# A change to a kernel

A Trainium2 kernel in Tile for eight cores. Each change is traced through the code before it is run; then its result is given, and at the end why.

## The reference

~~~python
import numpy as np
import jax
import jax.numpy as jnp
def _softmax(x, axis=-1):
    return jax.nn.softmax(x, axis=axis)
def _gelu(x):
    return jax.nn.gelu(x, approximate=True)
def _silu(x):
    return jax.nn.silu(x)
def _sigmoid(x):
    return jax.nn.sigmoid(x)
def _layernorm(x, axis=-1, eps=1e-05):
    m = jnp.mean(x, axis=axis, keepdims=True)
    v = jnp.var(x, axis=axis, keepdims=True)
    return (x - m) / jnp.sqrt(v + eps)
def _scatter_add(tgt, idx, src, axis=0):
    return tgt.at[idx].add(src)
def _segment_sum(src, seg, n):
    return jax.ops.segment_sum(src, seg, n)
kernel_name = 'mk_seq_preln_d1_jaxref_r8_322291'
def setup_float32(seed: int=0):
    np.random.seed(seed)
    _w = jnp.asarray
    def _L0_attn_setup():
        import jax, jax.numpy as jnp
        import numpy as np
        D_MODEL = 128
        NUM_HEADS = 16
        D_K = D_MODEL // NUM_HEADS
        MAX_LEN = 128
        BATCH = 8
        SEQ = 128
        key = jax.random.key(0)
        ks = jax.random.split(key, 12)
        s = 0.02
        inp = {'x': jax.random.normal(ks[0], (BATCH, SEQ, D_MODEL), dtype=jnp.float32), 'Wq': jax.random.normal(ks[1], (D_MODEL, D_MODEL), dtype=jnp.float32) * s, 'bq': jnp.zeros((D_MODEL,), dtype=jnp.float32), 'Wk': jax.random.normal(ks[2], (D_MODEL, D_MODEL), dtype=jnp.float32) * s, 'bk': jnp.zeros((D_MODEL,), dtype=jnp.float32), 'Wv': jax.random.normal(ks[3], (D_MODEL, D_MODEL), dtype=jnp.float32) * s, 'bv': jnp.zeros((D_MODEL,), dtype=jnp.float32), 'Wo': jax.random.normal(ks[4], (D_MODEL, D_MODEL), dtype=jnp.float32) * s, 'bo': jnp.zeros((D_MODEL,), dtype=jnp.float32), 'relative_k': jax.random.normal(ks[5], (2 * MAX_LEN - 1, D_K), dtype=jnp.float32), 'relative_v': jax.random.normal(ks[6], (2 * MAX_LEN - 1, D_K), dtype=jnp.float32)}
        return inp
    _L0_attn_in = _L0_attn_setup()
    def _L0_ffn_setup():
        import jax, jax.numpy as jnp
        import numpy as np
        TOP_K = 2
        def gelu(x):
            return jax.nn.gelu(x, approximate=False)
        key = jax.random.key(0)
        ks = jax.random.split(key, 6)
        B, L, D, H, E, S = (4, 256, 128, 256, 8, 2)
        sd = 0.02
        return {'x': jax.random.normal(ks[0], (B, L, D), dtype=jnp.float32), 'router_w': jax.random.normal(ks[1], (D, E), dtype=jnp.float32) * sd, 'router_b': jnp.zeros((E,), dtype=jnp.float32), 'w1': jax.random.normal(ks[2], (E, D, H), dtype=jnp.float32) * sd, 'b1': jnp.zeros((E, H), dtype=jnp.float32), 'w2': jax.random.normal(ks[3], (E, H, D), dtype=jnp.float32) * sd, 'b2': jnp.zeros((E, D), dtype=jnp.float32), 'sw1': jax.random.normal(ks[4], (S, D, H), dtype=jnp.float32) * sd, 'sb1': jnp.zeros((S, H), dtype=jnp.float32), 'sw2': jax.random.normal(ks[5], (S, H, D), dtype=jnp.float32) * sd, 'sb2': jnp.zeros((S, D), dtype=jnp.float32)}
    _L0_ffn_in = _L0_ffn_setup()
    _d = {'L0_attn_x': _L0_attn_in['x'], 'L0_attn_Wq': _L0_attn_in['Wq'], 'L0_attn_bq': _L0_attn_in['bq'], 'L0_attn_Wk': _L0_attn_in['Wk'], 'L0_attn_bk': _L0_attn_in['bk'], 'L0_attn_Wv': _L0_attn_in['Wv'], 'L0_attn_bv': _L0_attn_in['bv'], 'L0_attn_Wo': _L0_attn_in['Wo'], 'L0_attn_bo': _L0_attn_in['bo'], 'L0_attn_relative_k': _L0_attn_in['relative_k'], 'L0_attn_relative_v': _L0_attn_in['relative_v'], 'L0_ffn_router_w': _L0_ffn_in['router_w'], 'L0_ffn_router_b': _L0_ffn_in['router_b'], 'L0_ffn_w1': _L0_ffn_in['w1'], 'L0_ffn_b1': _L0_ffn_in['b1'], 'L0_ffn_w2': _L0_ffn_in['w2'], 'L0_ffn_b2': _L0_ffn_in['b2'], 'L0_ffn_sw1': _L0_ffn_in['sw1'], 'L0_ffn_sb1': _L0_ffn_in['sb1'], 'L0_ffn_sw2': _L0_ffn_in['sw2'], 'L0_ffn_sb2': _L0_ffn_in['sb2']}
    _x0 = _d['L0_attn_x']
    _d['L0_attn_x'] = jax.random.normal(jax.random.fold_in(jax.random.key(0), 1), (16, 512, 128), dtype=_x0.dtype)
    del _x0
    return _d
def reference_float32(L0_attn_x, L0_attn_Wq, L0_attn_bq, L0_attn_Wk, L0_attn_bk, L0_attn_Wv, L0_attn_bv, L0_attn_Wo, L0_attn_bo, L0_attn_relative_k, L0_attn_relative_v, L0_ffn_router_w, L0_ffn_router_b, L0_ffn_w1, L0_ffn_b1, L0_ffn_w2, L0_ffn_b2, L0_ffn_sw1, L0_ffn_sb1, L0_ffn_sw2, L0_ffn_sb2):
    def _L0_attn_ref(x, Wq, bq, Wk, bk, Wv, bv, Wo, bo, relative_k, relative_v):
        import jax, jax.numpy as jnp
        import numpy as np
        D_MODEL = 128
        NUM_HEADS = 16
        D_K = D_MODEL // NUM_HEADS
        MAX_LEN = 128
        BATCH = 8
        SEQ = 128
        B, L, D = x.shape
        H, dk = (NUM_HEADS, D_K)
        Q = (x @ Wq.T + bq).reshape(B, L, H, dk).transpose(0, 2, 1, 3)
        K = (x @ Wk.T + bk).reshape(B, L, H, dk).transpose(0, 2, 1, 3)
        V = (x @ Wv.T + bv).reshape(B, L, H, dk).transpose(0, 2, 1, 3)
        rel_pos = jnp.arange(L)[None, :] - jnp.arange(L)[:, None] + (MAX_LEN - 1)
        rel_k = relative_k[rel_pos]
        rel_v = relative_v[rel_pos]
        scale = 1.0 / np.sqrt(dk).astype(np.float32)
        scores = jnp.einsum('bhld,bhrd->bhlr', Q, K) * scale
        scores = scores + jnp.einsum('bhld,lrd->bhlr', Q, rel_k)
        attn = jax.nn.softmax(scores, axis=-1)
        out = jnp.einsum('bhlr,bhrd->bhld', attn, V)
        out = out + jnp.einsum('bhlr,lrd->bhld', attn, rel_v)
        out = out.transpose(0, 2, 1, 3).reshape(B, L, D)
        return out @ Wo.T + bo
    def _L0_ffn_ref(x, router_w, router_b, w1, b1, w2, b2, sw1, sb1, sw2, sb2):
        import jax, jax.numpy as jnp
        import numpy as np
        TOP_K = 2
        def gelu(x):
            return jax.nn.gelu(x, approximate=False)
        B, L, D = x.shape
        E = router_b.shape[0]
        S = sw1.shape[0]
        xf = x.reshape(-1, D)
        sh = gelu(jnp.einsum('nd,sdh->snh', xf, sw1) + sb1[:, None, :])
        shared_out = (jnp.einsum('snh,shd->nd', sh, sw2) + sb2.sum(0)) / S
        gates = xf @ router_w + router_b
        topv, topi = jax.lax.top_k(gates, TOP_K)
        probs = jax.nn.softmax(topv, axis=-1)
        comb = jnp.einsum('nke,nk->ne', jax.nn.one_hot(topi, E, dtype=xf.dtype), probs)
        h = gelu(jnp.einsum('nd,edh->enh', xf, w1) + b1[:, None, :])
        y = jnp.einsum('enh,ehd->end', h, w2) + b2[:, None, :]
        moe_out = jnp.einsum('ne,end->nd', comb, y)
        return (shared_out + moe_out).reshape(B, L, D)
    x = L0_attn_x
    x = x + _L0_attn_ref(_layernorm(x, axis=-1), L0_attn_Wq, L0_attn_bq, L0_attn_Wk, L0_attn_bk, L0_attn_Wv, L0_attn_bv, L0_attn_Wo, L0_attn_bo, L0_attn_relative_k, L0_attn_relative_v)
    x = x + _L0_ffn_ref(_layernorm(x, axis=-1), L0_ffn_router_w, L0_ffn_router_b, L0_ffn_w1, L0_ffn_b1, L0_ffn_w2, L0_ffn_b2, L0_ffn_sw1, L0_ffn_sb1, L0_ffn_sw2, L0_ffn_sb2)
    return x
_drawn_inputs = setup_float32
def setup_float32(seed=0):
    import zlib
    import numpy as np
    out = dict(_drawn_inputs(seed))
    spreads = {'L0_attn_bq': (0.0, 0.703),
     'L0_attn_bk': (0.0, 0.8),
     'L0_attn_bv': (0.0, 0.358),
     'L0_attn_bo': (0.0, 0.1),
     'L0_ffn_router_b': (0.0, 0.1),
     'L0_ffn_b1': (0.0, 0.688),
     'L0_ffn_b2': (0.0, 0.1),
     'L0_ffn_sb1': (0.0, 0.689),
     'L0_ffn_sb2': (0.0, 0.1)}
    factors = {'L0_attn_Wk': 8.0, 'L0_attn_Wv': 8.0}
    for name, (base, spread) in spreads.items():
        noise = np.random.default_rng([zlib.crc32(name.encode()), seed]).standard_normal(out[name].shape)
        drawn = base * np.exp(spread * noise) if base else spread * noise
        out[name] = jnp.asarray(drawn.astype(out[name].dtype))
    for name, factor in factors.items():
        out[name] = (out[name] * factor).astype(out[name].dtype)
    return out
def setup_inputs():
    return {k: jnp.asarray(v).astype(jnp.bfloat16) for k, v in setup_float32(0).items()}
def reference(**inputs):
    out = reference_float32(**{k: v.astype(jnp.float32) for k, v in inputs.items()})
    return jax.tree.map(lambda v: v.astype(jnp.bfloat16), out)
~~~

## The kernel

This version passes the check below. Parts that the changes do not touch are left out, as marked.

~~~python
import math
import concourse.bass as bass
from concourse import mybir
from concourse.masks import make_identity
BF = mybir.dt.bfloat16
F32 = mybir.dt.float32
ACT = mybir.ActivationFunctionType
ALU = mybir.AluOpType
AX = mybir.AxisListType
ENG = mybir.EngineType
OFF = 505
UW = 1024
# ... lines 13 to 18 left out
def kernel(tc, ins, outs):
    nc = tc.nc
    PE, DVE, SC, PL, SP = nc.tensor, nc.vector, nc.scalar, nc.gpsimd, nc.sync
    out = outs[0]
    x = ins["L0_attn_x"]
# ... lines 24 to 26 left out
    es = ExitStack()
    with es:
        cst = es.enter_context(tc.sbuf_pool(name="cst", bufs=1))
        dram = es.enter_context(tc.tile_pool(name="dram", bufs=1, space=bass.MemoryType.DRAM))
        apool = es.enter_context(tc.sbuf_pool(name="apool", bufs=8))
        fes = ExitStack()
        fr = fes.enter_context(tc.sbuf_pool(name="fr", bufs=1))
        es.enter_context(tc.manual_schedule(engines={ENG.PE, ENG.Activation, ENG.DVE, ENG.Pool}))
        def mm(o, l, r, start, stop=True):
            return PE.matmul(o, l, r, start=start, stop=stop, skip_group_check=True)
        rk, rv = ins["L0_attn_relative_k"], ins["L0_attn_relative_v"]
# ... lines 38 to 44 stand in the diff
        for hf in range(2):
# ... lines 46 to 57 stand in the diff
        DVE.memset(ones[:], 1.0)
        warm = cst.tile([128, 8], F32, name="warm")
        SC.activation(warm[:], ones[:], ACT.Exp)
        neghalf = cst.tile([128, 8], F32, name="neghalf")
        DVE.memset(neghalf[:], -0.5)
        euler = cst.tile([128, 8], F32, name="euler")
        DVE.memset(euler[:], math.e)
        ident = cst.tile([128, 128], BF, name="ident")
        make_identity(nc, ident[:])
        for c in range(2):
            DVE.memset(QL[:, c].rearrange("p l k b i -> p (l k b i)"), 0.0)
        wbase = 6 - 2 * q
        early = cst.tile([128, 4], BF, name="early")
        ql0 = QL[:, 0].rearrange("p l k b i -> p (l k b i)")
        DVE.tensor_copy(early[:, 0:1], ql0[:, bass.ds(wbase, 1)])
        DVE.tensor_copy(early[:, 1:2], ql0[:, bass.ds(q, 1)])
        extv = dram.tile([1024, 9], BF, name="extv")
        PL.dma_start(out=extv[0:129, 0:8], in_=rv[0:1, :].broadcast_to([129, 8]))
        PL.dma_start(out=extv[129:384, 0:8], in_=rv[:, :])
        PL.dma_start(out=extv[384:639, 0:8], in_=rv[:, :])
        PL.dma_start(out=extv[639:1024, 0:8], in_=rv[254:255, :].broadcast_to([385, 8]))
        PL.dma_start(out=extv[:, 8:9].rearrange("(p s) o -> p s o", p=128), in_=ones[:].unsqueeze(2))
        wbase = 6 - 2 * q
        maskh = cst.tile([128, 8], F32, name="maskh")
        DVE.tensor_reduce(maskh[:], ident[:].rearrange("p (f k d) -> p k f d", f=2, k=8), AX.XY, ALU.add)
        maskg = cst.tile([128, 4], F32, name="maskg")
        DVE.tensor_reduce(maskg[:], ident[:].rearrange("p (j g d) -> p g j d", j=4, g=4), AX.XY, ALU.add)
        selb = cst.tile([128, 8, 128], BF, name="selb")
        def build_selb():
            idv = ident[:].rearrange("p (f b k) -> p b f k", f=2, b=8)
            for b in range(8):
                PL.tensor_copy(selb[:, b, :].rearrange("p (m d) -> p m d", d=8).rearrange("p (f k) d -> p f k d", f=2),
                               idv[:, b].unsqueeze(3).broadcast_to([128, 2, 8, 8]))
        psS = es.enter_context(tc.psum_pool(name="psS", bufs=3))
        psA = es.enter_context(tc.psum_pool(name="psA", bufs=1))
        def ps2(dt=F32, n=1024):
            return psS.tile([128, n], dt, name="S")
        flip = [0]
        def ps1(dt=F32):
            flip[0] ^= 1
            return psA.tile([128, 512 if dt is F32 else 1024], dt, name="av" if flip[0] else "ar")
        wT = cst.tile([128, 4, 128], BF, name="wT")
        wc = fr.tile([128, 3, 128], BF, name="wc")
# ... lines 101 to 106 stand in the diff
        KT2 = cst.tile([128, 2, 8, 128], BF, name="KT2")
        V = cst.tile([128, 4, 8, 128], BF, name="V")
        xnTo = fr.tile([128, 4, 8, 16, 2], BF, name="xnTo")
        Qall = fr.tile([128, 4, 8, 32], BF, name="Qall")
        Qli = fr.tile([128, 3, 8, 8, 4], BF, name="Qli")
        Qd = dram.tile([3, 128, 256], BF, name="Qd")
        Qx = cst.tile([128, 8, 8, 128], BF, name="Qx")
# ... lines 114 to 116 left out
        def center(i):
            SC.activation(wj[:], wnat[:, i, :], ACT.Copy, scale=-1.0 / 128, accum_out=wnm[:, i:i + 1])
            SC.activation(wc[:, i, :], wnat[:, i, :], ACT.Identity, bias=wnm[:, i:i + 1])
        def bn(c, lo, hi):
            for i in range(lo, hi):
                DVE.bn_stats(stt[:, c, i, :], xt[:, c, i, :])
        def variance(pool, st, v, n, shape):
# ... lines 124 to 127 left out
            DVE.scalar_tensor_tensor(sv[:], st[(*at, 2)], 128e-5, st[(*at, 5)], ALU.add, ALU.add)
            DVE.scalar_tensor_tensor(d[:], d[:], 0.25, d[:], ALU.mult, ALU.mult)
            DVE.scalar_tensor_tensor(v, sv[:], 1.0 / 128, d[:], ALU.mult, ALU.add)
        def chunk_var(c, lo=0, hi=8):
            variance(fr, stt[:, c, lo:hi], var1[:, c, lo:hi], f"a{c}{lo}", [hi - lo])
            PL.tensor_tensor(rstd1[:, c, lo:hi], var1[:, c, lo:hi], neghalf[:, lo:hi], ALU.pow)
# ... lines 134 to 144 left out
        def own(c):
            DVE.tensor_copy(xnTo[:, c].unsqueeze(3), xnT[:, c].rearrange("p (b i q e) -> p b i q e", b=8, i=16, q=4)[:, :, :, bass.ds(q, 1), :])
        def qproj(c):
            p = ps1()
            mm(p[:, 0:256], wT[:, 1, :], xnTo[:, c].rearrange("p b i e -> p (b i e)"), True)
            DVE.tensor_scalar(Qall[:, c].rearrange("p b l -> p (b l)"), p[:, 0:256], bcol[:, 0:1], None, ALU.add)
        def kproj(c, hf, ev):
            p = ps1()
            mm(p[:, 0:512], wT[:, 0, :], xnT[:, c, 512 * hf:512 * hf + 512], True)
            ev(KT[:, c, 4 * hf:4 * hf + 4, :].rearrange("p b r -> p (b r)"), p[:, 0:512])
        def kt2(c):
            DVE.tensor_scalar(KT2[:, c - 2].rearrange("p b r -> p (b r)"), KT[:, c].rearrange("p b r -> p (b r)"), bcol[:, 1:2], None, ALU.add)
        def qx(eng, c, lo, hi):
            for k in range(lo, hi):
                if eng is SC:
                    SC.activation(Qx[:, k, :, 32 * c:32 * c + 32], Qall[:, c], ACT.Copy, scale=maskh[:, k:k + 1])
                else:
                    eng.tensor_scalar(Qx[:, k, :, 32 * c:32 * c + 32], Qall[:, c], maskh[:, k:k + 1], None, ALU.mult)
        def rowpos(l):
            return 16 * (l // 2) + 8 * (1 - l % 2)
        def ql(c):
            PL.tensor_copy(Qli[:, c - 1], Qall[:, c].rearrange("p b (i l) -> p l b i", l=8))
            SP.dma_start(out=Qd[c - 1], in_=Qli[:, c - 1].rearrange("p l b i -> p (l b i)"))
            qv = Qd[c - 1].rearrange("(f k d) (l m) -> f l d k m", f=2, k=8, l=8)
            for l in range(8):
                for f in range(2):
                    SP.dma_start(out=QL[64 * f + rowpos(l):64 * f + rowpos(l) + 8, c - 1, l].rearrange("p k b i -> p k (b i)"), in_=qv[f, l])
        def chunk_v(c, hf):
# ... lines 173 to 180 stand in the diff
        extkr = fr.tile([128, 2, 16, 8], BF, name="extkr")
        kd = dram.tile([8, 1024], BF, name="kd")
        DVE.tensor_copy(extkr[:, 0], rkn[:, 0, :].unsqueeze(1).broadcast_to([128, 16, 8]))
        DVE.tensor_copy(extkr[0:127, 1], rkn[0:127, 1, :].unsqueeze(1).broadcast_to([127, 16, 8]))
        cp = DVE.tensor_copy
        prk = ps1(BF)
        PE.transpose(prk[:, 0:128], extkr[:, 0].rearrange("p h d -> p (h d)"), ident[:])
# ... lines 188 to 193 stand in the diff
        chunk_var(0, 4, 8)
        DVE.tensor_copy(RkW[:, 384:639], prk[:, 0:255])
# ... lines 196 to 209 stand in the diff
        trans(0, 1, SC.copy)
        bn(1, 0, 3)
        DVE.tensor_copy(bcol[:, 1:2], RkW[:, 638:639])
# ... lines 213 to 244 stand in the diff
        rbb = cst.tile([128, 8], BF, name="rbb")
        b1n = cst.tile([20, 128], BF, name="b1n")
        b2n = cst.tile([10, 128], BF, name="b2n")
        SP.dma_start(out=b1n[0:4, :], in_=ins["L0_ffn_sb1"].rearrange("e (c h) -> (e c) h", c=2))
        SP.dma_start(out=b1n[4:20, :], in_=ins["L0_ffn_b1"].rearrange("e (c h) -> (e c) h", c=2))
        SP.dma_start(out=b2n[0:8, :], in_=ins["L0_ffn_b2"][:, :])
        SP.dma_start(out=b2n[8:10, :], in_=ins["L0_ffn_sb2"][:, :])
        def ffn_loads():
            SP.dma_start(out=w1[:, 0:2, :], in_=ins["L0_ffn_sw1"].rearrange("e d h -> d e h"))
            SP.dma_start(out=w2[:, 0:2], in_=ins["L0_ffn_sw2"].rearrange("e (c h) d -> h e c d", c=2))
            SP.dma_start(out=w1[:, 2:10, :], in_=ins["L0_ffn_w1"].rearrange("e d h -> d e h"))
            SP.dma_start(out=w2[:, 2:10], in_=ins["L0_ffn_w2"].rearrange("e (c h) d -> h e c d", c=2))
            SP.dma_start(out=rw[:], in_=ins["L0_ffn_router_w"][:, :])
            SP.dma_start(out=rbb[:], in_=row("L0_ffn_router_b").broadcast_to([128, 8]))
        xres = cst.tile([128, 4, 2, 128], F32, name="xres")
        ocs = [cst.tile([128, 8, 32], F32, name=f"oc{i}") for i in range(2)]
        ocn = cst.tile([128, 4, 2, 8, 16], BF, name="ocn")
        R = cst.tile([128, 128], F32, name="R")
        Rb = cst.tile([128, 128], BF, name="Rb")
        orel = cst.tile([128, 8, 32], BF, name="orel")
        OT = cst.tile([32, 8, 2, 8, 8], BF, name="OT")
        Ats = {}
        AVt = {}
        def pair(lb, c, s):
# ... lines 269 to 275 left out
            S = psS.tile([128, 2, 512], F32, name="S")
# ... lines 277 to 290 left out
            elif not skip:
                for g in range(2):
                    I = li0 // 8 + g
                    u0 = 128 * c - 32 * I + OFF
                    for f in range(2):
                        lo = 64 * f
                        mm(S[:, f, 256 * g:256 * g + 256], RkS[lo:lo + 64, u0:u0 + 128],
                           QL[lo:lo + 64, I // 4 - 1, :, :, 4 * bq:4 * bq + 4, I % 4].rearrange("p l k b -> p l b k"), False)
            SC.activation(A[:, 16 * lh:16 * lh + 16, :].rearrange("p l (f b m) -> p f l b m", f=2, b=2)[:, :, :, bq, :],
                          S[:].rearrange("p f (l m) -> p f l m", l=16), ACT.Exp)
        def av_part(lb, bq, c, alt=False):
            if c == 0:
                AVt[bq] = psS.tile([128, 4, 32, 4], F32, name="S") if alt else psA.tile([128, 4, 32, 4], F32, name="av")
            av = AVt[bq]
            A = Ats[(lb, c)][:].rearrange("p l (f b k) -> p f b l k", f=2, b=8)
            for b4 in range(4):
                b = 4 * bq + b4
                for j in range(4):
                    mm(av[32 * j:32 * j + 32, b4], V[:, c, b, 32 * j:32 * j + 32],
                       A[:, j // 2, b, :, 4 * (j % 2):4 * (j % 2) + 4], b4 == 0 and c == 0)
            if c == 3:
                o = ocs[lb % 2][:, 4 * bq:4 * bq + 4, :]
                DVE.tensor_scalar(o, av[:, :, :, 0], maskg[:, 0:1], None, ALU.mult)
                for g in range(1, 4):
                    DVE.scalar_tensor_tensor(o, av[:, :, :, g], maskg[:, g:g + 1], o, ALU.mult, ALU.add)
        def ar_part(lb, c, h):
            if c == 0 and h == 0:
                AVt["ar"] = psA.tile([128, 32, 9], F32, name="ar")
            ar = AVt["ar"]
            for l in range(16 * h, 16 * h + 16):
                kk = 128 * c - lstat(32 * lb + l) + OFF
                mm(ar[:, l, :], Ats[(lb, c)][:, l, :], RV[:, kk, :], l == 0 and c == 0)
            if c == 3 and h == 1:
                sl = slice(32 * lb, 32 * lb + 32)
                DVE.reciprocal(R[:, sl], ar[:, :, 8])
# ... lines 326 to 333 stand in the diff
            for f in range(2):
                DVE.tensor_copy(OT[:, :, f].rearrange("p b k d -> p d b k"), t1[:, :, f])
# ... lines 336 to 342 stand in the diff
            for b in range(8):
                PE.transpose(rel[:, 32 * b:32 * b + 32], OT[:, b].rearrange("p f k d -> p (f k d)"), ident[0:32, 0:32])
# ... lines 345 to 364 stand in the diff
            scale_x(PL, c, 6, 8)
        b1T = cst.tile([128, 20], F32, name="b1T")
        def bias1():
            p = ps1(BF)
            PE.transpose(p[:, 0:20], b1n[:], ident[0:20, 0:20])
            DVE.tensor_copy(b1T[:], p[:, 0:20])
        L = {}
# ... lines 372 to 377 stand in the diff
                              ("pr", [2, 8], F32), ("dif", [8], F32), ("vd", [8], F32), ("vs", [8], F32)):
                L[n] = lt.tile([128, *sh], dt, name=n)
            L["cT"] = lt.tile([10, 1024], BF, name="cT")
            PL.memset(L["cT"][:], 0.5)
            L["osb"] = [lt.tile([128, 2, 2, 128], BF, name=f"osb{i}") for i in range(2)]
# ... lines 383 to 389 stand in the diff
            t = slice(2 * lb, 2 * lb + 2)
            for e in range(2):
                DVE.bn_stats(st2[:, 2 * lb + e, :], x1[:, lb, e, :])
            DVE.tensor_tensor(d[:, t], st2[:, t, 1], st2[:, t, 4], ALU.subtract)
            DVE.scalar_tensor_tensor(sv[:, t], st2[:, t, 2], 128e-5, st2[:, t, 5], ALU.add, ALU.add)
            DVE.scalar_tensor_tensor(d[:, t], d[:, t], 0.25, d[:, t], ALU.mult, ALU.mult)
            DVE.scalar_tensor_tensor(v2[:, t], sv[:, t], 1.0 / 128, d[:, t], ALU.mult, ALU.add)
            PL.tensor_tensor(v2[:, t], v2[:, t], neghalf[:, 0:2], ALU.pow)
            DVE.tensor_tensor(m2[:, t], st2[:, t, 1], st2[:, t, 4], ALU.add)
            DVE.tensor_scalar_mul(m2[:, t], m2[:, t], 0.5)
        def post2d(lb):
            x1, xn2, v2, m2 = L["x1"], L["xn2"], L["v2"], L["m2"]
            for e in range(2):
# ... lines 403 to 416 stand in the diff
            for e in range(2):
                DVE.max(m8[:, 2 * lb + e, :], g[:, 2 * lb + e, :])
            DVE.tensor_tensor(dif[:, t], m8[:, t, 1], m8[:, t, 0], ALU.subtract)
            PL.tensor_tensor(dif[:, t], euler[:, 0:2], dif[:, t], ALU.pow)
        def post4d(lb):
            g, m8, dif, pr, sel, comb, combb = L["g"], L["m8"], L["dif"], L["pr"], L["sel"], L["comb"], L["combb"]
            t = slice(2 * lb, 2 * lb + 2)
            bc = [128, 2, 8]
            DVE.tensor_scalar(pr[:, 0, t], dif[:, t], 1.0, None, ALU.add)
            DVE.tensor_tensor(sel[:, t], g[:, t], m8[:, t, 0:1].broadcast_to(bc), ALU.is_ge)
            DVE.reciprocal(pr[:, 0, t], pr[:, 0, t])
            DVE.tensor_tensor(comb[:, t], g[:, t], m8[:, t, 1:2].broadcast_to(bc), ALU.is_ge)
            DVE.tensor_tensor(pr[:, 1, t], pr[:, 0, t], dif[:, t], ALU.mult)
            DVE.tensor_tensor(pr[:, 0, t], pr[:, 0, t], pr[:, 1, t], ALU.subtract)
            DVE.tensor_tensor(comb[:, t], comb[:, t], pr[:, 1, t].unsqueeze(2).broadcast_to(bc), ALU.mult)
            DVE.tensor_tensor(sel[:, t], sel[:, t], pr[:, 0, t].unsqueeze(2).broadcast_to(bc), ALU.mult)
# ... lines 433 to 439 stand in the diff
        hs = {}
        def ffn_h(hf, e):
            p = psS.tile([128, 2, 512], F32, name="S")
            h = L["hpool"].tile([128, 2, 512], BF, name="h")
            for c in range(2):
                mm(p[:, c, :], w1[:, e, 128 * c:128 * c + 128], L["xn2T"][:, 4 * hf:4 * hf + 4, :].rearrange("p t d -> p (t d)"), True)
            for c in range(2):
                SC.activation(h[:, c, :], p[:, c, :], ACT.Gelu, bias=b1T[:, 2 * e + c:2 * e + c + 1])
            hs[(hf, e)] = h
        ys = {}
        def ffn_y(hf, e):
            h = hs.pop((hf, e))
            x1, comb = L["x1"], L["comb"]
            if e != 1:
                ys[0] = psA.tile([128, 512], F32, name="av" if e % 2 == 0 else "ar")
            y = ys[0]
            for t in range(4):
                for c in range(2):
                    mm(y[:, 128 * t:128 * t + 128], h[:, c, 128 * t:128 * t + 128], w2[:, e, c, :], t == 0 and c == 0 and e != 1)
                if e == 1:
                    tt = 4 * hf + t
                    mm(y[:, 128 * t:128 * t + 128], L["cT"][:, 128 * tt:128 * tt + 128], b2n[:], False)
# ... lines 462 to 468 stand in the diff
                    DVE.scalar_tensor_tensor(o, y[:, 128 * t:128 * t + 128], comb[:, 4 * hf + t, e - 2:e - 1], ai, ALU.mult, ALU.add)
        ov = out.rearrange("(h b) (hf lb i q e) d -> hf h lb b i q (e d)", h=2, hf=2, lb=2, q=4, e=2)
        def gather(hf):
            every, osb = L["every"][hf], L["osb"][hf]
            with tc.collective(replica_groups=[list(range(8))], shared_outs=[every[:]], sems=1) as cc:
                (recv,) = cc.sems
                cc.remote_dma_broadcast_einops(every[:], osb[:].rearrange("p b e d -> p (b e d)"), remote_sem=recv, repeat="R p f -> S p R f")
                cc.wait_inc(recv, 16, acquire=[every[:]])
            for h in range(2):
                for lb in range(2):
                    SP.dma_start(out=ov[hf, h, lb], in_=every[:, 4 * h:4 * h + 4, 256 * lb:256 * lb + 256])
        def av(lb, bq, *cs):
            for c in cs:
                av_part(lb, bq, c)
        def ar(lb, *us):
            for u in us:
                ar_part(lb, u // 2, u % 2)
# ... lines 486 to 547 stand in the diff
        def P(lb, j):
            for n in (2 * j, 2 * j + 1):
                if lb < 3:
                    pair(lb, n // 4, n % 4)
# ... lines 552 to 564 stand in the diff
        P(1, 4)
        av(0, 1, 2, 3)
        P(1, 5)
        ar(0, 2, 3)
        P(1, 6)
        ar(0, 4, 5)
        P(1, 7)
        ar(0, 6, 7)
        open_late()
        P(2, 0)
# ... lines 575 to 630 stand in the diff
        av(3, 1, 3)
# ... lines 632 to 675 stand in the diff
~~~

## The check

Each version is built for the chip and then run in the instruction-level simulator with its race detector on. The run must end, and the outputs must be finite and agree with the reference within bounds. A version can fail by a data race, a semaphore race, a deadlock, NaN or inf, wrong values, a read of memory that it has not written, or a refusal by the build. The simulator fills memory that was never written with NaN and refuses most reads of bytes that still belong to an earlier tile. Tile gives a tile its slot at its first write; tiles of one tag take their slots in the order in which the code first writes them, while other ready work may be reordered; a deadlock over slots is found when the kernel is built.

## Change 1, to the kernel above

~~~diff
--- before.py
+++ after.py
@@ -38,7 +38,7 @@
         xt = fr.tile([128, 4, 8, 128], BF, name="xt")
         xv = x.rearrange("b (c p) d -> c p b d", p=128)
         wnat = fr.tile([128, 4, 128], BF, name="wnat")
-        brow = cst.tile([1, 128], BF, name="brow")
+        brow = cst.tile([2, 128], BF, name="brow")
         rkn = fr.tile([128, 2, 8], BF, name="rkn")
         def row(n):
             return ins[n].rearrange("(o d) -> o d", o=1)
@@ -46,12 +46,13 @@
             SP.dma_start(out=xt[:, 0, 4 * hf:4 * hf + 4], in_=xv[0, :, 4 * hf:4 * hf + 4])
         SC.dma_start(out=rkn[:, 0, :], in_=rk[0:128, :])
         SC.dma_start(out=rkn[0:127, 1, :], in_=rk[128:255, :])
+        SC.dma_start(out=wnat[:, 2, :], in_=ins["L0_attn_Wv"][:, :])
         SP.dma_start(out=wnat[:, 0, :], in_=ins["L0_attn_Wk"][:, :])
         SP.dma_start(out=wnat[:, 1, :], in_=ins["L0_attn_Wq"][:, :])
         SP.dma_start(out=brow[0:1, :], in_=row("L0_attn_bq"))
+        SP.dma_start(out=brow[1:2, :], in_=row("L0_attn_bv"))
         for c in range(1, 4):
             SP.dma_start(out=xt[:, c], in_=xv[c])
-        SP.dma_start(out=wnat[:, 2, :], in_=ins["L0_attn_Wv"][:, :])
         SP.dma_start(out=wnat[:, 3, :], in_=ins["L0_attn_Wo"][:, :])
         QL = cst.tile([128, 3, 8, 8, 8, 4], BF, name="QL")
         ones = cst.tile([128, 8], BF, name="ones")
@@ -101,6 +102,8 @@
         wnm = fr.tile([128, 3], F32, name="wnm")
         wj = fr.tile([128, 128], BF, name="wj")
         bcol = cst.tile([128, 2], F32, name="bcol")
+        bvt = cst.tile([128, 128], BF, name="bvt")
+        bob2 = cst.tile([128, 128], F32, name="bob2")
         xn = fr.tile([128, 4, 8, 128], BF, name="xn")
         xnT = fr.tile([128, 4, 1024], BF, name="xnT")
         KT = cst.tile([128, 4, 8, 128], BF, name="KT")
@@ -173,8 +176,7 @@
             p = ps1()
             for i in range(4):
                 mm(p[:, 128 * i:128 * i + 128], xnT[:, c, 512 * hf + 128 * i:512 * hf + 128 * i + 128], wT[:, 2, :], i == 0)
-            DVE.tensor_tensor(V[:, c, 4 * hf:4 * hf + 4, :], p[:, 0:512].rearrange("p (t d) -> p t d", d=128),
-                              bvb[:].unsqueeze(1).broadcast_to([128, 4, 128]), ALU.add)
+            DVE.tensor_copy(V[:, c, 4 * hf:4 * hf + 4, :].rearrange("p t d -> p (t d)"), p[:, 0:512])
         RkW = fr.tile([128, 1024], BF, name="RkW")
         RkT = cst.tile([128, 1024], BF, name="RkT")
         RkS = cst.tile([128, 1024], BF, name="RkS")
@@ -188,6 +190,7 @@
         PE.transpose(prk[:, 128:255], extkr[0:127, 1].rearrange("p h d -> p (h d)"), ident[0:127, 0:127])
         center(0)
         center(1)
+        center(2)
         bn(0, 0, 4)
         chunk_var(0, 0, 4)
         bn(0, 4, 8)
@@ -196,14 +199,16 @@
         PL.tensor_copy(RkW[:, 129:384], RkW[:, 384:639])
         PL.tensor_copy(RkW[:, 0:129], RkW[:, 384:385].broadcast_to([128, 129]))
         PL.tensor_copy(RkW[:, 639:1024], RkW[:, 638:639].broadcast_to([128, 385]))
+        PL.tensor_copy(RkT[:, 0:1018], RkW[:, bass.ds(wbase, 1018)])
         pw = ps1(BF)
         for i in range(2):
             PE.transpose(pw[:, 128 * i:128 * i + 128], wc[:, i, :], ident[:])
-        PE.transpose(pw[:, 256:257], brow[:], ident[0:1, 0:1])
+        PE.transpose(pw[:, 256:258], brow[:], ident[0:2, 0:2])
         scale_x(DVE, 0, 0, 4)
         DVE.tensor_scalar(wT[:, 0, :], pw[:, 0:128], SCALE, None, ALU.mult)
         DVE.tensor_copy(wT[:, 1, :], pw[:, 128:256])
         DVE.tensor_copy(bcol[:, 0:1], pw[:, 256:257])
+        DVE.tensor_copy(bvt[:], pw[:, 257:258].broadcast_to([128, 128]))
         scale_x(DVE, 0, 4, 6)
         scale_x(SC, 0, 6, 8)
         trans(0, 0, cp)
@@ -213,32 +218,29 @@
         own(0)
         kproj(0, 0, SC.copy)
         qproj(0)
-        DVE.tensor_copy(RkT[:, 0:1018], RkW[:, bass.ds(wbase, 1018)])
-        qx(DVE, 0, 0, 5)
+        qx(DVE, 0, 0, 4)
         qx(SC, 0, 5, 8)
+        qx(PL, 0, 4, 5)
         kproj(0, 1, SC.copy)
         bn(1, 3, 8)
         chunk_var(1)
-        PL.memset(QL[:, 2].rearrange("p l k b i -> p (l k b i)"), 0.0)
         SP.dma_start(out=kd[:, :], in_=RkW[0:8, :])
         for lh in range(4):
             ksrc = kd[:, bass.ds(wbase + (24 - 8 * lh), 993)]
             for f in range(2):
                 SP.dma_start(out=RkS[64 * f + 16 * lh:64 * f + 16 * lh + 16, 25:1017],
                              in_=bass.AP(ksrc.tensor, ksrc.offset, [[1, 2], [1024, 8], [1, 992]]))
-        bvb = cst.tile([128, 128], BF, name="bvb")
-        SP.dma_start(out=bvb[:], in_=row("L0_attn_bv").broadcast_to([128, 128]))
         RV = cst.tile([128, KW, 9], BF, name="RV")
+        bob = cst.tile([128, 128], BF, name="bob")
+        SP.dma_start(out=bob[:], in_=row("L0_attn_bo").broadcast_to([128, 128]))
         vsrc = extv[bass.ds(wbase, KW + 127), :]
         SP.dma_start(out=RV[:].rearrange("p k d -> p (k d)"), in_=bass.AP(vsrc.tensor, vsrc.offset, [[9, 128], [1, KW * 9]]))
         def late_loads():
-            bob = cst.tile([128, 128], BF, name="bob")
-            SP.dma_start(out=bob[:], in_=row("L0_attn_bo").broadcast_to([128, 128]))
             xo = fr.tile([128, 4, 256], BF, name="xo")
             xov = x.rearrange("b (lb i q e) d -> lb b i q (e d)", lb=4, q=4, e=2)
             for lb in range(4):
                 SP.dma_start(out=xo[:, lb, :].rearrange("p (o f) -> p o f", o=1), in_=xov[lb][:, :, bass.ds(q, 1), :])
-            return bob, xo
+            return xo
         w1 = cst.tile([128, 10, 256], BF, name="w1")
         w2 = cst.tile([128, 10, 2, 128], BF, name="w2")
         rw = cst.tile([128, 8], BF, name="rw")
@@ -326,8 +328,15 @@
                 DVE.tensor_tensor(orel[:].rearrange("p d l -> p l d"), ar[:, :, 0:8],
                                   R[:, sl].unsqueeze(2).broadcast_to([128, 32, 8]), ALU.mult)
                 DVE.tensor_copy(Rb[:, sl], R[:, sl])
+        chain = {"n": 0}
+        def cps(dt):
+            if "S" not in chain:
+                return psS.tile([128, 1024 if dt is F32 else 2048], dt, name="S")
+            chain["n"] ^= 1
+            p = chain["S"][:, chain["n"]]
+            return p if dt is F32 else p.bitcast(BF)
         def t1_part(lb, alt=False):
-            t1 = (psS.tile([128, 2048], BF, name="S")[0:32, 0:1024].rearrange("p (d f b k) -> p d f b k", d=8, f=2, b=8) if alt
+            t1 = (cps(BF)[0:32, 0:1024].rearrange("p (d f b k) -> p d f b k", d=8, f=2, b=8) if alt
                   else psA.tile([32, 8, 2, 8, 8], BF, name="ar"))
             for d in range(8):
                 PE.transpose(t1[:, d].rearrange("p f b k -> p (f b k)"), orel[:, d, :], ident[:])
@@ -336,7 +345,7 @@
         def t2_part(lb, alt=False):
             sl = slice(32 * lb, 32 * lb + 32)
             oc = ocs[lb % 2]
-            t2 = psS.tile([128, 1024], F32, name="S") if alt else psA.tile([128, 512], F32, name="ar")
+            t2 = cps(F32) if alt else psA.tile([128, 512], F32, name="ar")
             rel = t2[:, 256:384].bitcast(BF)
             for b in range(8):
                 mm(t2[:, 32 * b:32 * b + 32], selb[:, b, :], Rb[:, sl], b == 0)
@@ -345,20 +354,21 @@
             DVE.tensor_tensor(oc[:], oc[:], t2[:, 0:256].rearrange("p (b l) -> p b l", b=8), ALU.mult)
             DVE.tensor_tensor(ocn[:, lb].rearrange("p e b i -> p b i e"), oc[:].rearrange("p b (i e) -> p b i e", e=2),
                               rel.rearrange("p (b i e) -> p b i e", b=8, e=2), ALU.add)
-        def vproj(c):
-            chunk_v(c, 0)
-            chunk_v(c, 1)
         def wv2():
             p = ps1(BF)
             PE.transpose(p[:, 0:128], wc[:, 2, :], ident[:])
             PE.transpose(p[:, 128:256], wnat[:, 3, :], ident[:])
             DVE.tensor_copy(wT[:, 2:4, :].rearrange("p a b -> p (a b)"), p[:, 0:256])
+        def out_bias():
+            p = ps1()
+            mm(p[:, 0:128], bvt[:], wT[:, 3, :], True)
+            DVE.tensor_tensor(bob2[:], p[:, 0:128], bob[:], ALU.add)
         hold = {}
         def xo_load():
-            hold["bob"], hold["xo"] = late_loads()
+            hold["xo"] = late_loads()
         def residual():
             PL.tensor_tensor(xres[:], hold["xo"][:].rearrange("p b (e d) -> p b e d", e=2),
-                             hold["bob"][:].unsqueeze(1).unsqueeze(1).broadcast_to([128, 4, 2, 128]), ALU.add)
+                             bob2[:].unsqueeze(1).unsqueeze(1).broadcast_to([128, 4, 2, 128]), ALU.add)
             PL.tensor_scalar(w2[:, 0:2], w2[:, 0:2], 0.5, None, ALU.mult)
         def norm_x(c):
             scale_x(DVE, c, 0, 6)
@@ -372,6 +382,7 @@
         def open_late():
             fes.close()
             lt = es.enter_context(tc.sbuf_pool(name="lt", bufs=1, reuse_waits="tile"))
+            L["tpool"] = es.enter_context(tc.sbuf_pool(name="tpool", bufs=3, reuse_waits="tile"))
             L["hpool"] = es.enter_context(tc.sbuf_pool(name="hpool", bufs=7, reuse_waits="tile"))
             for n, sh, dt in (("x1", [4, 2, 128], F32), ("xn2", [8, 128], BF), ("xn2T", [8, 128], BF), ("comb", [8, 8], F32), ("combb", [8, 8], BF),
                               ("st2", [8, 6], F32), ("v2", [8], F32), ("m2", [8], F32), ("g", [8, 8], F32), ("m8", [8, 8], F32), ("sel", [8, 8], F32),
@@ -383,7 +394,7 @@
             L["every"] = [lt.tile([128, 8, 512], BF, name=f"every{i}") for i in range(2)]
         def post1(lb):
             x1, st2, v2, m2, d, sv = L["x1"], L["st2"], L["v2"], L["m2"], L["vd"], L["vs"]
-            p = ps2()
+            p = cps(F32)
             for e in range(2):
                 mm(p[:, 128 * e:128 * e + 128], ocn[:, lb, e].rearrange("p b i -> p (b i)"), wT[:, 3, :], e == 0)
             DVE.tensor_tensor(x1[:, lb], p[:, 0:256].rearrange("p (e d) -> p e d", e=2), xres[:, lb], ALU.add)
@@ -403,14 +414,14 @@
                 i = 2 * lb + e
                 DVE.tensor_scalar(xn2[:, i, :], x1[:, lb, e, :], m2[:, i:i + 1], v2[:, i:i + 1], ALU.subtract, ALU.mult)
         def post2t(lb):
-            p = ps2(BF, 2048)
+            p = cps(BF)
             for e in range(2):
                 PE.transpose(p[:, 128 * e:128 * e + 128], L["xn2"][:, 2 * lb + e, :], ident[:])
             DVE.tensor_copy(L["xn2T"][:, 2 * lb:2 * lb + 2, :].rearrange("p t d -> p (t d)"), p[:, 0:256])
         def post3(lb):
             g, m8, dif = L["g"], L["m8"], L["dif"]
             t = slice(2 * lb, 2 * lb + 2)
-            p = ps2()
+            p = cps(F32)
             for e in range(2):
                 mm(p[:, 8 * e:8 * e + 8], L["xn2T"][:, 2 * lb + e, :], rw[:], e == 0)
             DVE.tensor_tensor(g[:, t], p[:, 0:16].rearrange("p (t e) -> p t e", t=2), rbb[:].unsqueeze(1).broadcast_to([128, 2, 8]), ALU.add)
@@ -433,7 +444,7 @@
             DVE.tensor_tensor(comb[:, t], comb[:, t], sel[:, t], ALU.add)
             DVE.tensor_copy(combb[:, t], comb[:, t])
         def post4t(lb):
-            p = ps2(BF, 2048)
+            p = cps(BF)
             for e in range(2):
                 PE.transpose(p[0:8, 128 * e:128 * e + 128], L["combb"][:, 2 * lb + e, :], ident[:])
             DVE.tensor_copy(L["cT"][0:8, 256 * lb:256 * lb + 256], p[0:8, 0:256])
@@ -462,7 +473,12 @@
             a = x1[:, 2 * hf:2 * hf + 2]
             if e == 1:
                 DVE.tensor_tensor(a, a, y[:].rearrange("p (b e d) -> p b e d", b=2, e=2), ALU.add)
-            elif e > 1:
+            elif e < 8:
+                tmp = L["tpool"].tile([128, 2, 2, 128], F32, name="tmp")
+                DVE.tensor_tensor(tmp[:].rearrange("p b e d -> p (b e) d"), y[:].rearrange("p (t d) -> p t d", t=4),
+                                  comb[:, 4 * hf:4 * hf + 4, e - 2:e - 1].broadcast_to([128, 4, 128]), ALU.mult)
+                PL.tensor_tensor(a, a, tmp[:], ALU.add)
+            else:
                 for t in range(4):
                     ai = x1[:, 2 * hf + t // 2, t % 2, :]
                     o = ai if e < 9 else L["osb"][hf][:, t // 2, t % 2, :]
@@ -486,62 +502,58 @@
         def P0(*ns):
             for n in ns:
                 pair(0, n // 4, n % 4)
-        bn(2, 0, 4)
-        P0(0)
+        bn(2, 0, 8)
+        P0(0, 1, 2, 3)
         norm_x(1)
+        chunk_var(2)
         trans(1, 0, cp)
         trans(1, 1, cp)
-        P0(1)
-        bn(2, 4, 8)
-        chunk_var(2)
         kproj(1, 0, cp)
-        P0(2)
         kproj(1, 1, cp)
+        P0(4, 5)
         own(1)
-        P0(3)
         qproj(1)
         ql(1)
+        norm_x(2)
         bn(3, 0, 4)
-        norm_x(2)
-        P0(4)
+        P0(6)
         trans(2, 0, cp)
         trans(2, 1, cp)
+        kproj(2, 0, cp)
+        kproj(2, 1, cp)
+        kt2(2)
         bn(3, 4, 8)
         chunk_var(3)
-        P0(5)
-        kproj(2, 0, cp)
-        P0(6)
-        kproj(2, 1, cp)
-        kt2(2)
+        PL.memset(QL[:, 2].rearrange("p l k b i -> p (l k b i)"), 0.0)
         own(2)
-        P0(7)
+        P0(7, 8)
+        qproj(2)
+        ql(2)
         norm_x(3)
+        P0(9)
         trans(3, 0, cp)
         trans(3, 1, cp)
-        P0(8)
-        qproj(2)
-        ql(2)
         kproj(3, 0, cp)
         kproj(3, 1, cp)
         kt2(3)
-        P0(9)
         own(3)
-        center(2)
-        P0(10)
+        P0(10, 11)
         qproj(3)
+        ql(3)
         qx(DVE, 1, 0, 8)
-        ql(3)
-        P0(11)
+        build_selb()
         wv2()
-        P0(12)
-        build_selb()
-        vproj(0)
-        P0(13)
         xo_load()
         ffn_loads()
+        P0(12)
+        chunk_v(0, 0)
+        P0(13)
+        chunk_v(1, 0)
         P0(14)
-        vproj(1)
+        chunk_v(2, 0)
         P0(15)
+        chunk_v(3, 0)
+        out_bias()
         for c in (2, 3):
             qx(PL, c, 0, 8)
         residual()
@@ -552,13 +564,15 @@
                 else:
                     pair(lb, (n % 8) // 2, 2 * (n % 2) + n // 8)
         P(1, 0)
-        vproj(2)
-        vproj(3)
-        bias1()
+        chunk_v(0, 1)
+        chunk_v(1, 1)
         av(0, 0, 0, 1)
         P(1, 1)
         av(0, 0, 2, 3)
         P(1, 2)
+        chunk_v(2, 1)
+        chunk_v(3, 1)
+        bias1()
         ar(0, 0, 1)
         P(1, 3)
         av(0, 1, 0, 1)
@@ -575,56 +589,56 @@
         av(1, 0, 0, 1)
         t1_part(0)
         P(2, 1)
+        t2_part(0)
         av(1, 0, 2, 3)
         P(2, 2)
-        t2_part(0)
+        ar(1, 0, 1)
+        P(2, 3)
+        post1(0)
         av(1, 1, 0, 1)
-        P(2, 3)
+        post2d(0)
+        P(2, 4)
+        post2t(0)
         av(1, 1, 2, 3)
-        P(2, 4)
-        ar(1, 0, 1)
-        post1(0)
         P(2, 5)
+        post3(0)
         ar(1, 2, 3)
-        post2d(0)
         P(2, 6)
-        post2t(0)
+        post4d(0)
         ar(1, 4, 5)
         P(2, 7)
-        post3(0)
+        post4t(0)
         ar(1, 6, 7)
         P(3, 0)
         av(2, 0, 0, 1)
         t1_part(1)
-        post4d(0)
         P(3, 1)
         t2_part(1)
         av(2, 0, 2, 3)
         P(3, 2)
-        post4t(0)
-        av(2, 1, 0, 1)
-        ar(2, 0)
+        ar(2, 0, 1)
         P(3, 3)
         post1(1)
-        av(2, 1, 2, 3)
-        ar(2, 1, 2)
+        av(2, 1, 0, 1, 2, 3)
+        post2d(1)
         P(3, 4)
-        ar(2, 3, 4, 5)
-        post2d(1)
+        post2t(1)
+        ar(2, 2, 3, 4)
         P(3, 5)
-        post2t(1)
+        post3(1)
+        ar(2, 5, 6, 7)
         av(3, 0, 0, 1)
-        ar(2, 6, 7)
         P(3, 6)
-        post3(1)
+        post4d(1)
         av(3, 0, 2, 3)
+        t1_part(2, alt=True)
         ar(3, 0, 1)
         P(3, 7)
-        t1_part(2, alt=True)
-        post4d(1)
+        post4t(1)
         ar(3, 2, 3, 4)
         av(3, 1, 0, 1, 2)
         SC.activation(warm[:], ones[:], ACT.Gelu)
+        chain["S"] = psS.tile([128, 2, 512], F32, name="S")
         ffn_h(0, 0)
         ffn_h(0, 1)
         ar(3, 5, 6, 7)
@@ -632,44 +646,42 @@
         t2_part(2, alt=True)
         ffn_h(0, 2)
         t1_part(3, alt=True)
-        post4t(1)
         post1(2)
         ffn_h(0, 3)
         ffn_y(0, 0)
+        ffn_y(0, 1)
         t2_part(3, alt=True)
+        post2d(2)
         ffn_h(0, 4)
-        post2d(2)
+        ffn_y(0, 2)
         post1(3)
-        ffn_y(0, 1)
+        ffn_h(0, 5)
         post2t(2)
-        ffn_h(0, 5)
+        ffn_y(0, 3)
         post2d(3)
-        ffn_y(0, 2)
+        ffn_h(0, 6)
         post3(2)
-        ffn_h(0, 6)
+        ffn_y(0, 4)
+        ffn_h(0, 7)
         post2t(3)
-        ffn_y(0, 3)
+        ffn_y(0, 5)
         post4d(2)
+        ffn_h(0, 8)
         post3(3)
-        ffn_h(0, 7)
-        ffn_y(0, 4)
+        ffn_y(0, 6)
+        ffn_h(0, 9)
+        post4t(2)
+        ffn_y(0, 7)
         post4d(3)
-        ffn_h(0, 8)
-        post4t(2)
-        ffn_y(0, 5)
+        ffn_h(1, 0)
+        ffn_y(0, 8)
+        ffn_h(1, 1)
         post4t(3)
-        ffn_h(0, 9)
-        ffn_y(0, 6)
-        ffn_h(1, 0)
-        ffn_y(0, 7)
-        ffn_h(1, 1)
-        ffn_y(0, 8)
-        ffn_h(1, 2)
         ffn_y(0, 9)
         gather(0)
-        ffn_h(1, 3)
+        ffn_h(1, 2)
         for e in range(10):
+            if e + 3 < 10:
+                ffn_h(1, e + 3)
             ffn_y(1, e)
-            if e + 4 < 10:
-                ffn_h(1, e + 4)
         gather(1)
~~~

### Trace

**Step 1. Inventory, in the diff's order.**
- `brow` becomes [2,128], with row 1 = bv. The Wv load moves to the ACT queue.
- New cst tiles are `bvt` (256 B) and `bob2` (512 B). `chunk_v` becomes a plain copy without a bias.
- `center(2)` moves earlier. The `RkT` copy moves from DVE to Pool. The transpose of `brow` fills `pw[:, 256:258]`, and `bvt` is filled from column 257.
- `qx(…,0,…)` is split over three engines. The memset of `QL[:, 2]` moves. `bvb` goes; `bob` loads earlier.
- `cps` and `chain` give PSUM tiles of tag "S" or halves of one "S" tile; t1, t2 and the post functions use them.
- `vproj` is split into `chunk_v` calls. `out_bias` is new, and `residual` uses `bob2`.
- `tpool` has 3 slots of 2048 B. `ffn_y` gets a branch `elif e < 8` with `tmp` and a Pool add.
- The schedule is rewritten.

**Step 2. Is bv carried correctly?** The softmax weights sum to 1, so the bias adds bv to each attention output, and bv @ Wo.T to the projection. `PE.transpose(pw[:, 256:258], brow[:], ident[0:2, 0:2])` gives bq in column 256 and bv in 257. Two bf16 elements fill one aligned word, which is the safe form of the transpose write in the Trainium skill's PSUM page. The read at column 257 starts 2 bytes past a word, and that page allows such a read. `mm(p[:, 0:128], bvt[:], wT[:, 3, :], True)` gives sum over k of bv[k]·WoT[k,n] in every row. `wv2()` writes `wT[:, 3]` earlier, and `bob2` is written before `residual()`. The algebra holds.

**Step 3. Moved loads and copies.** `center(2)` reads `wnat[:, 2]`, loaded on the ACT queue before it. The Pool copy reads `RkW[:, wbase:wbase+1018]`. With wbase at most 6 it ends at 1024, and the four pieces 0:129, 129:384, 384:639 and 639:1024 precede it. Both operands are in SBUF and share partitions, so no Q7 core needs another core's data. How `q` is made available to Pool is in left-out lines, and nothing printed makes it illegal. For chunk 0, `qx` covers k 0-3, 4 and 5-7, all eight. The `QL[:, 2]` memset precedes `ql(3)`, and its first reader is lb = 3.

**Step 4. V before its readers.** `av(0, 0, …)` reads V at b 0-3, for c 0-3. `chunk_v(0..3, 0)` come before it, during P0(12)-P0(15). `av(0, 1, …)` reads b 4-7, and its `chunk_v(0..3, 1)` are all issued before `ar(0, 0, 1)`. At `chunk_v(2, 1)` the bq = 0 accumulator has had its c == 3 reads issued, and no "ar" accumulator is open yet. The flipping `ps1` tags therefore do not wait on an open tile.

**Step 5. Can PSUM slots deadlock?** "S" has three slots. The chain tile is first written by `t2_part(2, alt=True)`, after `ffn_h(0,0)` and `ffn_h(0,1)` take two. After that the chain keeps one slot, and `ffn_h` cycles through two, each released by its Gelu. Each chain half is 512 fp32, one 2 KiB bank, so a start in one half clears no bits of the other. The bf16 view has 1024 elements, exactly what t1 uses. `t1_part(2, alt=True)` runs before the chain exists and takes an ordinary "S" tile. "ar" is opened by `ar(2, 0, 1)` after `t2_part(1)`, and closed by `ar(2, 5, 6, 7)`. No cycle appears.

**Step 6. Is there SBUF room?** The late stack counts cst, apool, lt, tpool and hpool. With small tiles padded to 32 B, and KW = 890 inferred from OFF + 384, the printed cst tiles come to 96,576 B. If A is [128,32,128] bf16, apool holds 65,536 B. lt is 30,240 B, tpool 6,144 B and hpool 14,336 B. The sum is 212,832 B against about 208 KiB. It just fits, with next to nothing to spare, but A, KW and the statistics tiles are declared in left-out lines. This is a real residual risk, not a finding.

**Step 7. The new branch of `ffn_y`, by hand.** Old code:
`if e == 1: …` / `elif e > 1:`. For e = 0 neither ran: shared expert 0 stayed in `ys[0]`, and e = 1 accumulated on top before one add. New code:
`if e == 1: …` / `elif e < 8:` / `else:`.
- e = 0: the first test is false, and 0 < 8 is true. The body runs, although y holds only shared expert 0. The bounds are `comb[:, 4 * hf:4 * hf + 4, e - 2:e - 1]` = -2:-1. NumPy-like slicing of a size-8 dimension makes that 6:7, the weight of routed expert 6. So `tmp` = y0·comb[6], and `PL.tensor_tensor(a, a, tmp[:], ALU.add)` adds it to x1.
- e = 1: the matmuls continue in the same tile, since `if e != 1` skips a new one. The DVE read in step e = 0 does not alter the PSUM data, so y0 + y1 + biases is added in full. The earlier term is pure excess.
- e = 2: slice 0:1, correct. e = 7: slice 5:6, correct.
- e = 8 and 9: the `else`, with slices 6:7 and 7:8, correct; e = 9 goes to `osb`.

Does something stop e = 0 earlier? Lines 450-461 are printed up to the hunk's first line `a = x1[...]`, and contain no return. `ffn_y(0, 0)` and `ffn_y(1, 0)` are both called. Nothing closes this.

**Step 8. Size of the excess.** `comb` for lb 0 and 1 is written by `post4d(0)` and `post4d(1)` before `ffn_y(0, 0)`, so the read is finite. For hf = 1, `post4d(2)` and `post4d(3)` precede it as well. Comb[6] is nonzero for tokens that pick expert 6, about a quarter of them, with a weight around one half. y0 sums 256 products of a gelu of roughly 0.45 with a halved weight of about 0.01, near 0.07. The excess is around 0.035 typically and 0.1 to 0.2 at the tails, a visible share of the FFN term and well over bf16 rounding for many elements.

**Step 9. Ordering around `tmp`.** For e 2-7 DVE writes `tmp`, Pool reads it and updates `a`, and at e = 8 DVE reads `a`. All are tracked tiles, and three slots rotate with Pool as the releaser. `hs.pop` always finds its entry: the loop has `ffn_h(1, e + 3)` issued before `ffn_y(1, e)`, and at most a few of the seven h slots are live. No race arises.

**Step 10. Weighing.** The certain fault is the e = 0 pass through `elif e < 8`, on both halves and every schedule, with finite values. Less likely alternatives are a build refusal, over the tight space or the negative slice, and bounds loose enough to miss the excess. The forecast is wrong values.

Verdict before the run: it gives wrong values (chance of passing: 9 in 100).

### Result

The version gave wrong values.

~~~text
AssertionError: relative error 2.311925e-02 > 2e-2
assert 0.023119251763642445 < 0.02
~~~

## Trying a fix

Step 7 names the fault: `elif e < 8:` admits e = 0, so both `ffn_y(0, 0)` and `ffn_y(1, 0)` add a spurious product. Step 8's rough size fits relative error 0.0231 against the bound 0.02. The final `else:` must exclude e = 0 too.

~~~diff
--- before.py
+++ after.py
@@ -474,10 +474,10 @@
             if e == 1:
                 DVE.tensor_tensor(a, a, y[:].rearrange("p (b e d) -> p b e d", b=2, e=2), ALU.add)
-            elif e < 8:
+            elif 1 < e < 8:
                 tmp = L["tpool"].tile([128, 2, 2, 128], F32, name="tmp")
                 DVE.tensor_tensor(tmp[:].rearrange("p b e d -> p (b e) d"), y[:].rearrange("p (t d) -> p t d", t=4),
                                   comb[:, 4 * hf:4 * hf + 4, e - 2:e - 1].broadcast_to([128, 4, 128]), ALU.mult)
                 PL.tensor_tensor(a, a, tmp[:], ALU.add)
-            else:
+            elif e >= 8:
                 for t in range(4):
                     ai = x1[:, 2 * hf + t // 2, t % 2, :]
~~~

With both tests bounded, e = 0 only leaves its sum in `ys[0]` for e = 1, and experts 2 to 9 keep their slices and their single add. Two `tmp` tiles fewer are made and no space is added. The failing version built and ran to the comparison, so room and slots are settled. The remaining risk is a second, smaller numerical error hidden under 0.0231, for example in the moved bv bias. A pass is very likely. Chance of passing: 94 in 100.

The patched version passed the check.

The pass confirms that the two bounds close the numerical fault in the simulator; the patched version was not run on a chip. The patch cures the fault: the product at e = 0 is gone, and no order is added. It gives up no part of the change, since e = 2 to 7 still use `tmp` and the Pool add. Both edits ran together, so neither is proven alone. Testing `e == 0` first with an empty body would serve equally.

## Why change 1 failed

The e = 0 tile is half of a pair: `if e != 1` opens no new tile at e = 1, and the sum of the two is added to `x1` once, at e = 1. Any product of the tile that is added to `x1` at e = 0 is therefore extra. The earlier kernel protected this with `elif e > 1`, which let e = 0 match no branch. The excess is ordinary arithmetic in the program, so a chip would give wrong numbers too (not run).

The trace in hindsight. The forecast was right, and Step 7 decided it by running `ffn_y` at e = 0 and by finding both calls. Step 6's thin margin rested on the left-out shape of A and an inferred KW; that the version reached a comparison settles that it builds, and that the build accepts the negative slice, which Step 7 read as "NumPy-like". No run printed which column that slice read. Step 8's size was an estimate, and the message shows a total error only just over the bound. Step 3 left Pool's `q` to unseen lines. The patched version keeps `chain`, `tpool`, `bvt` and the moved copies and passes, so those doubts close for the simulator.

To carry over. When a branch chain that treats loop indices differently is rewritten with new bounds, run every index through it, above all one that formerly matched no branch, and check what an index such as `e - 2` becomes there.
